# A change to a kernel

A Trainium2 kernel in raw Bass. Each change is traced through the code before it is run; then its result is given, and at the end why.

## The inputs

The reference program's inputs, by name, type and shape:

~~~text
x: float32 [64, 256, 256]
ctx_1024: float32 [64, 77, 256]
g_xattn: float32 [1]
g_ffn: float32 [1]
L0_xattn_Wq: float32 [256, 256]
L0_xattn_Wkv: float32 [256, 512]
L0_xattn_Wfc: float32 [256, 256]
L0_xattn_fc_b: float32 [256]
L0_xattn_qn_w: float32 [64]
L0_xattn_kn_w: float32 [64]
L0_ffn_Wr: float32 [8, 256]
L0_ffn_We: float32 [8, 256, 256]
~~~

## The kernel

This version passes the check below. Parts that the changes do not touch are left out, as marked.

~~~python
from contextlib import ExitStack
import concourse.bass as bass
from concourse import mybir
F32 = mybir.dt.float32
F32R = mybir.dt.float32r
BF16 = mybir.dt.bfloat16
ALU = mybir.AluOpType
ACT = mybir.ActivationFunctionType
AX = mybir.AxisListType
P = 128
B, LQ, D = 64, 256, 256
LK = 77
H, DH = 4, 64
E, TOPK = 8, 2
CAP = int(LQ * TOPK / E * 1.5) + 1
EPS = 1e-5
KC = D // P
BP = 2
PAIRS = B // BP
SUB = LQ // P
T = BP * SUB
TOK = T * P
HK = H * LK
PC = -(-HK // P)
SPLIT_TERMS = ((0, 0), (0, 1), (1, 0))
BIG = 3.0e38
V_BLOCKS = ((0, 0), (1, 0), (1, 1), (2, 1))
def v_pieces():
    for h in range(H):
        row = h * LK
        while row < (h + 1) * LK:
            c = row // P
            end = min((h + 1) * LK, (c + 1) * P)
            yield V_BLOCKS.index((c, h // 2)), row - c * P, row - h * LK, end - row, h
            row = end
class Pair:
    def __init__(self, j, c):
        self.n = 2 * j + c
        self.half = j + c // 2
        self.parity = c % 2
class Signal:
    def __init__(self, sem, per_pair, unit=1):
        self.sem, self.per_pair, self.unit = sem, per_pair, unit
    def at(self, pair, k=None):
        return (pair.n * self.per_pair + (self.per_pair if k is None else k)) * self.unit
    def before(self, pair, back=1):
        n = pair.n - (back - 1)
        if isinstance(n, int):
            n = max(n, 0)
        return n * (self.per_pair * self.unit)
def build(nc, x, ctx_in, g_xattn, g_ffn, Wq, Wkv, Wfc, fc_b, qn_w, kn_w, Wr, We, out):
    es = ExitStack()
    with es:
        def sb(name, shape, dt=F32):
            return es.enter_context(nc.sbuf_tensor(name, shape, dt))
        def bank(name):
            return es.enter_context(nc.psum_tensor(name, [P, 512], F32))
        def sem(name):
            return es.enter_context(nc.semaphore(name))
        def sig(name, per_pair, unit=1):
            return Signal(sem(name), per_pair, unit)
# ... lines 62 to 65 left out
        before = sb("before", [P, P], BF16)
# ... lines 67 to 96 left out
        kn = sb("kn", [LK, BP, D])
        kd = sb("kd", [P, BP, KC, 2, LK])
        v_nat = sb("v_nat", [LK, 2 * BP, D], F32R)
        vf = sb("vf", [P, 2 * BP, len(V_BLOCKS), P], F32R)
        qT = sb("qT", [P, KC, TOK])
        q_sq = sb("q_sq", [P, SUB, SUB * D])
        q_ss = sb("q_ss", [P, T * H])
        q_ve = sb("q_ve", [P, T * H])
        q_r = sb("q_r", [P, T, H])
        s_max = sb("s_max", [P, T, H])
        s_bias = sb("s_bias", [P, T, H])
        probs = sb("probs", [P, T, PC * P])
        p_sum = sb("p_sum", [P, T, H])
# ... lines 110 to 129 left out
        both = sb("both", [P, T, E], BF16)
# ... lines 131 to 139 left out
        a_sum = sb("a_sum", [P, 2, D])
        y = sb("y", [P, T, D])
        bkA, bkB, bkC, bkD, bkE, bkF = (bank(f"bk{c}") for c in "ABCDEF")
        bkM = [bank("bkM0"), bank("bkM1")]
        cT_psum = bkE[:, 0:KC * BP * LK]
        kT_psum = bkD[:, 0:BP * KC * LK].rearrange("p (b m k) -> p b m k", b=BP, m=KC)
        lgT_ps = bkC[0:2 * E, :]
        lg_ps = bkC[:, 0:T * 2 * E].rearrange("p (t a e) -> p t a e", a=2, e=E)
        pos_ps = bkC[:, T * 2 * E:T * 3 * E]
        front_banks = [bkA, bkB]
        front_banks_in_fill = [bkM[0], bkM[1]]
        kv_bank = [bkD, bkE]
        s_bank = [bkA, bkB, bkD, bkE]
        o_bank = [bkF, bkC]
        fc_bank = [bkA, bkB]
        x2T_bank = [bkF, bkC]
        ROUTE_HALF, GAP_STEP, ROUTE_STEPS = 7, 9, 14
        w_in = sem("w_in")
        stage_in = [sem(f"stage_in{n}") for n in range(6)]
        stage_used = sem("stage_used")
        const_ready = sem("const_ready")
        tanh_ready = sem("tanh_ready")
        hi_ready = sem("hi_ready")
        setup_v = sem("setup_v")
        waits_alone = sem("waits_alone")
# ... lines 165 to 183 left out
        V_PIECES = list(v_pieces())
# ... lines 185 to 187 left out
        kn_done = sig("kn_done", BP)
        kT_ps = sig("kT_ps", 1)
        kd_done = sig("kd_done", 2)
        q_ps = sig("q_ps", SUB)
        q_sq_done = sig("q_sq_done", SUB)
        q_nat_done = sig("q_nat_done", SUB)
        q_ss_done = sig("q_ss_done", SUB)
        qT_ps = sig("qT_ps", SUB)
        qT_done = sig("qT_done", SUB)
        q_ve_done = sig("q_ve_done", SUB)
        q_r_done = sig("q_r_done", SUB)
        s_ps = sig("s_ps", T)
        s_max_done = sig("s_max_done", T)
        s_bias_done = sig("s_bias_done", T)
        exp_done = sig("exp_done", T)
        p_inv_done = sig("p_inv_done", T)
        probs_done = sig("probs_done", T)
        pT_ps = sig("pT_ps", T)
        pT_hi = sig("pT_hi", T)
        pT_lo = sig("pT_lo", T)
        o_ps = sig("o_ps", BP)
        o_hi = sig("o_hi", BP)
        o_lo = sig("o_lo", BP)
        fc_ps = sig("fc_ps", 2)
        x1_done = sig("x1_done", 2)
        stats2_done = sig("stats2_done", T)
# ... lines 214 to 226 left out
        GATE_STEPS = 8
        gate_chain = sig("gate_chain", GATE_STEPS)
        pos_done = sig("pos_done", 1)
        CH = T * E // 2
# ... lines 231 to 235 left out
        def chunked(a, n):
            return a.rearrange("p (k f) -> p k f", f=n)
        weights = [
            (chunked(stage[:, 0, KC * D:3 * KC * D], 2 * D), Wkv.rearrange("(k p) f -> p k f", p=P), None, wkv),
            (chunked(stage[:, 0, 0:KC * D], D), Wq.rearrange("(k p) f -> p k f", p=P), None, wq),
            (chunked(stage[:, 0, 3 * KC * D:4 * KC * D], D), Wfc.rearrange("(k p) f -> p k f", p=P),
             tanh_g[:, 0:1], wfc),
            (stage_r[:], Wr.rearrange("e (k p) -> p k e", p=P), None,
             wr[:].rearrange("p k a e -> p a k e")),
        ] + [(chunked(stage[:, 1 - k], D), We[:, k * P:(k + 1) * P, :].rearrange("e p f -> p e f"),
              tanh_g[:, 1:2], we[:, :, k].rearrange("p a (e f) -> p a e f", f=D)) for k in range(KC)]
        FRONT_WEIGHTS = 4
        UNGATED = 2
        STAGE0_USERS = 3
        SLOTS = T * E // 2
        def v_cols(b):
            return kv_bank[b][0:LK, D:2 * D]
        def p_chunks(t):
            return s_bank[t][:, 0:PC * P].rearrange("p (c q) -> p c q", c=PC)
        def o_half(b):
            return o_bank[b][:].rearrange("p (m q) -> p m q", m=KC)
        def front_bank(f, i):
            return (front_banks_in_fill if f.n == 1 else front_banks)[i]
        def qT_half(f, i):
            return front_bank(f, i)[:].rearrange("p (m c) -> p m c", m=KC)
        def product(out, pairs):
            terms = [(l[a], r[b]) for l, r in pairs for a, b in SPLIT_TERMS]
            for i, (l, r) in enumerate(terms):
                mm = nc.tensor.matmul(out, l, r, start=(i == 0), stop=(i == len(terms) - 1))
            return mm
        ZEROS, BIAS_G, SETUP_V = 3, 4, 5
        def tile_before_last(m, t):
            other = y_done[(t + 2) % T]
            return other.before(m) if t < 2 else other.at(m)
        LEAD = 2
        def chunk_of(k, m, p):
            c = k + LEAD
            return (m, c) if c < SLOTS else (p, c - SLOTS)
        def pipeline(engine, fill, step):
            def pair(n):
                return Pair(0, n) if n < PAIRS else None
            fill()
            for n in range(PAIRS):
                step(pair(n), pair(n + 1), pair(n + 2), pair(n + 3))
        block = es.enter_context(nc.Block())
        @block.sync
        def _(sp):
            def load(pair):
                for used in (xb_done, xn1_done, cT_ps):
                    sp.wait_ge(used.sem, used.before(pair, 2))
                    sp.sem_inc(waits_alone, 1)
                sp.dma_start(ctx_sb[:, pair.parity], ctx_v[pair.n]).then_inc(ctx_sem[pair.parity], 16)
                sp.dma_start(x_sb[:, pair.parity].rearrange("p (b s) d -> p b (s d)", b=BP),
                             x_v[pair.n]).then_inc(x_in[pair.parity], 16)
            def load_weights(ns):
                for n in ns:
                    view, src = weights[n][0:2]
                    if n == len(weights) - 1:
                        sp.wait_ge(stage_used, STAGE0_USERS)
                    if src.shape[-1] == E:
                        with nc.allow_non_contiguous_dma("router weights, once"):
                            for k in range(KC):
                                sp.dma_start(view[:, k], src[:, k]).then_inc(stage_in[n], 16)
                    else:
                        sp.dma_start(view, src).then_inc(stage_in[n], 16)
            load(Pair(0, 0))
            load_weights(range(UNGATED))
            with nc.allow_non_contiguous_dma("small one-time loads"):
                for dst, src in ((tanh_g[:, 0:1], g_xattn.partition_broadcast(P)),
                                 (tanh_g[:, 1:2], g_ffn.partition_broadcast(P)),
                                 (bias_bc[:], fc_b.partition_broadcast(P)),
                                 (qk_w[0:DH, 0:1], qn_w.rearrange("(d o) -> d o", o=1)),
                                 (qk_w[DH:P, 0:1], qn_w.rearrange("(d o) -> d o", o=1)),
                                 (qk_w[0:DH, 1:2], kn_w.rearrange("(d o) -> d o", o=1)),
                                 (qk_w[DH:P, 1:2], kn_w.rearrange("(d o) -> d o", o=1))):
                    sp.dma_start(dst, src).then_inc(w_in, 16)
            load_weights(range(UNGATED, FRONT_WEIGHTS))
            load(Pair(0, 1))
            load_weights(range(FRONT_WEIGHTS, len(weights)))
            def put_v(f):
                sp.wait_ge(v_lo.sem, v_lo.at(f))
                sp.sem_inc(waits_alone, 1)
                sp.wait_ge(o_ps.sem, o_ps.before(f))
                sp.sem_inc(waits_alone, 1)
                for block, row, k, n, h in V_PIECES:
                    sp.dma_start(vf[row:row + n, :, block, (h % 2) * DH:(h % 2 + 1) * DH].bitcast(F32),
                                 v_nat[k:k + n, :, h * DH:(h + 1) * DH].bitcast(F32)).then_inc(v_put.sem, 16)
            def store(pair, b):
                for t in range(b * SUB, (b + 1) * SUB):
                    sp.wait_ge(y_done[t].sem, y_done[t].at(pair))
                    sp.sem_inc(waits_alone, 1)
                sp.dma_start(out_v[pair.n][:, b], y[:, b * SUB:(b + 1) * SUB].rearrange("p s d -> p (s d)")
                             ).then_inc(y_out[b].sem, 16)
            def step(m, p, f, ahead):
                if ahead:
                    load(ahead)
                if f:
                    put_v(f)
                store(m, 0)
                store(m, 1)
            def fill():
                put_v(Pair(0, 0))
                load(Pair(0, 2))
                put_v(Pair(0, 1))
# ... lines 340 to 343 left out
        def _(pool):
# ... lines 345 to 357 left out
            def pow_m_half(dst, src, n, parts):
                return nc.gpsimd.tensor_tensor(dst, src, minus_half[0:parts, 0:n], ALU.pow)
            def ln1(f):
                pool.wait_ge(var1_done.sem, var1_done.at(f))
                pool.wait_ge(xn1_done.sem, xn1_done.before(f))
                pow_m_half(rstd1[:], ve1[:], T, P).then_inc(rstd1_done.sem, 1)
            def make_xb(f, t):
                pool.wait_ge(setup_v, BIAS_G)
                pool.wait_ge(x1_done.sem, x1_done.before(f))
                nc.gpsimd.tensor_tensor(xb[:, t], x_sb[:, f.parity, t], bias_g[:], ALU.add
                                        ).then_inc(xb_done.sem, 1)
            def ln2(p):
                pool.wait_ge(var2_done.sem, var2_done.at(p))
                pool.wait_ge(xn2_done.sem, xn2_done.before(p))
                pow_m_half(rstd2[:], ve2[:], T, P).then_inc(rstd2_done.sem, 1)
            def k_rsqrt(f):
                pool.wait_ge(k_ss_done.sem, k_ss_done.at(f))
                pow_m_half(k_r[:], k_ve[:], BP * H, LK).then_inc(k_r_done.sem, 1)
            def q_rsqrt(f, i):
                pool.wait_ge(q_ve_done.sem, q_ve_done.at(f, i + 1))
                half = slice(i * SUB * H, (i + 1) * SUB * H)
                pow_m_half(q_r[:].rearrange("p t h -> p (t h)")[:, half], q_ve[:, half], SUB * H, P
                           ).then_inc(q_r_done.sem, 1)
            def normalise(f, t):
                pool.wait_ge(p_inv_done.sem, p_inv_done.at(f, t + 1))
                pr = probs[:, t, 0:HK].rearrange("p (h k) -> p h k", k=LK)
                nc.gpsimd.tensor_tensor(pr, pr, p_inv[:, t].unsqueeze(2).to_broadcast([P, H, LK]), ALU.mult
                                        ).then_inc(probs_done.sem, 1)
# ... lines 386 to 425 left out
            def first_round(f, g):
                ln1(f)
                k_rsqrt(f)
                make_xb(f, 0)
                ln1(g)
                q_rsqrt(f, 0)
                q_rsqrt(f, 1)
                for t in (1, 3, 2):
                    make_xb(f, t)
                for t in range(T):
                    normalise(f, t)
            def second_round(p, f):
                k_rsqrt(f)
                ln2(p)
                q_rsqrt(f, 0)
                q_rsqrt(f, 1)
                for t in range(T):
                    make_xb(f, t)
                for t in range(T):
                    normalise(f, t)
            def fill():
                first_round(Pair(0, 0), Pair(0, 1))
                second_round(Pair(0, 0), Pair(0, 1))
            def step(m, p, f, ahead):
                slots(m, p, f)
            pipeline(pool, fill, step)
        @block.scalar
        def _(act):
            def gates():
                act.wait_ge(w_in, 16 * 7)
                nc.scalar.activation(tanh_g[:], tanh_g[:], ACT.Tanh).then_inc(tanh_ready, 1)
                act.wait_ge(tanh_ready, 1)
            def weights_hi(ns):
                for n in ns:
                    view, src, scale, w = weights[n]
                    act.wait_ge(stage_in[n], 16 * (KC if src.shape[-1] == E else 1))
                    if scale is None:
                        nc.scalar.activation(w[:, 0], view, ACT.Copy).then_inc(hi_ready, 1)
                    else:
                        nc.scalar.activation(w[:, 0], view, ACT.Copy, scale=scale).then_inc(hi_ready, 1)
            def copy(dst, src, **kw):
                return nc.scalar.activation(dst, src, ACT.Copy, **kw)
            def ln1(f):
                act.wait_ge(shift1_done.sem, shift1_done.at(f))
                act.wait_ge(xT_ps.sem, xT_ps.before(f))
                act.wait_ge(qT_ps.sem, qT_ps.before(f))
                for t in range(T):
                    nc.scalar.activation(xn1[:, t], x_sb[:, f.parity, t], ACT.Identity,
                                         scale=rstd1[:, t:t + 1], bias=shift1[:, t:t + 1]
                                         ).then_inc(xn1_done.sem, 1)
            def ln2(p):
                act.wait_ge(shift2_done.sem, shift2_done.at(p))
                act.wait_ge(x2T_ps.sem, x2T_ps.before(p))
                for t in range(T):
                    nc.scalar.activation(xn2[:, t], x1[:, p.parity, t], ACT.Identity,
                                         scale=rstd2[:, t:t + 1], bias=shift2[:, t:t + 1]
                                         ).then_inc(xn2_done.sem, 1)
            def ctx_hi(f):
                act.wait_ge(cT_ps.sem, cT_ps.at(f))
                act.wait_ge(kv_ps.sem, kv_ps.before(f))
                copy(cT[:, 0], cT_psum.rearrange("p (k c) -> p k c", k=KC)).then_inc(cT_hi.sem, 1)
            def xT_part(f, k):
                act.wait_ge(xT_ps.sem, xT_ps.at(f, k + 1))
                act.wait_ge(q_ps.sem, q_ps.before(f))
                copy(xT[:, 0, k], front_bank(f, k)[:]).then_inc(xT_hi.sem, 1)
            def kv(f, b):
                act.wait_ge(kv_ps.sem, kv_ps.at(f, b + 1))
                act.wait_ge(k_ss_done.sem, k_ss_done.before(f))
                nc.scalar.activation(k_sq[:, b], kv_bank[b][0:LK, 0:D], ACT.Square
                                     ).then_inc(k_sq_done.sem, 1)
                act.wait_ge(v_put.sem, v_put.before(f))
                copy(v_nat[:, b], v_cols(b)).then_inc(v_hi.sem, 1)
            def q(f, i):
                act.wait_ge(q_ps.sem, q_ps.at(f, i + 1))
                act.wait_ge(q_ss_done.sem, q_ss_done.before(f))
                nc.scalar.activation(q_sq[:, i], front_bank(f, i)[:], ACT.Square).then_inc(q_sq_done.sem, 1)
                act.wait_ge(xT_ps.sem, xT_ps.at(f))
                copy(q_nat[:, 2 * i:2 * i + 2], front_bank(f, i)[:].rearrange("p (t d) -> p t d", d=D)
                     ).then_inc(q_nat_done.sem, 1)
            def q_part(f, i):
                act.wait_ge(qT_ps.sem, qT_ps.at(f, i + 1))
                act.wait_ge(s_ps.sem, s_ps.before(f))
                copy(qT[:, :, i * LQ:(i + 1) * LQ], qT_half(f, i)).then_inc(qT_done.sem, 1)
            def k_part(f):
                act.wait_ge(kT_ps.sem, kT_ps.at(f))
                act.wait_ge(s_ps.sem, s_ps.before(f))
                for j in range(2):
                    h = slice(j * DH, (j + 1) * DH)
                    copy(kd[h, :, :, j], kT_psum[h], scale=qk_w[h, 2:3]).then_inc(kd_done.sem, 1)
            def exps(f, t):
                act.wait_ge(s_bias_done.sem, s_bias_done.at(f, t + 1))
                if t == 0:
                    act.wait_ge(pT_ps.sem, pT_ps.before(f))
                for h in range(H):
                    ins = nc.scalar.activation(probs[:, t, h * LK:(h + 1) * LK],
                                               s_bank[t][:, h * LK:(h + 1) * LK], ACT.Exp,
                                               scale=q_r[:, t, h:h + 1], bias=s_bias[:, t, h:h + 1],
                                               accum_out=p_sum[:, t, h:h + 1])
                ins.then_inc(exp_done.sem, 1)
            def pT_part(f, t):
                act.wait_ge(pT_ps.sem, pT_ps.at(f, t + 1))
                act.wait_ge(o_ps.sem, o_ps.before(f))
                copy(pT[:, 0, t // SUB, :, t % SUB], p_chunks(t)).then_inc(pT_hi.sem, 1)
            def o_part(f, b):
                act.wait_ge(o_ps.sem, o_ps.at(f, b + 1))
                act.wait_ge(fc_ps.sem, fc_ps.before(f))
                copy(oT[:, 0, :, b * LQ:(b + 1) * LQ], o_half(b)).then_inc(o_hi.sem, 1)
            def x2T_part(p, k):
                act.wait_ge(x2T_ps.sem, x2T_ps.at(p, k + 1))
                act.wait_ge(moe_ps.sem, moe_ps.before(p, 2))
                act.wait_ge(lg_done.sem, lg_done.before(p, 2))
                copy(x2T[:, p.parity, 0, k], x2T_bank[k][:]).then_inc(x2T_hi.sem, 1)
            def logits(p):
                act.wait_ge(lgT_ready.sem, lgT_ready.at(p))
                act.wait_ge(lg_done.sem, lg_done.before(p))
                copy(lgT[:], lgT_ps).then_inc(lgT_copied.sem, 1)
            def router_exp(p):
                act.wait_ge(top2.sem, top2.at(p, GAP_STEP))
                act.wait_ge(gate_chain.sem, gate_chain.before(p))
                nc.scalar.activation(egap[:], gap[:], ACT.Exp).then_inc(egap_done.sem, 1)
            def experts(m, c):
                t = c // (E // 2)
                act.wait_ge(moe_ps.sem, moe_ps.at(m, c + 1))
                act.wait_ge(gate_chain.sem, gate_chain.at(m))
                act.wait_ge(y_done[(t + 2) % T].sem, tile_before_last(m, t))
                for i in range(2):
                    e = 2 * (c % (E // 2)) + i
                    ins = nc.scalar.activation(a_out[:, t % 2, (e // 4) * 2 + i],
                                               bkM[1][:, i * D:(i + 1) * D], ACT.Copy,
                                               scale=gate[:, m.parity, t, e:e + 1])
                ins.then_inc(a_ready.sem, 1)
            def chunk(k, m, p):
                pair, c = chunk_of(k, m, p)
                if pair:
                    experts(pair, c)
# ... lines 561 to 672 left out
            def fill():
                first_round(Pair(0, 0), Pair(0, 1))
                second_round(Pair(0, 0), Pair(0, 1))
            def step(m, p, f, ahead):
                for k in range(SLOTS):
                    slot(k, m, p, f)
            pipeline(act, fill, step)
        @block.vector
        def _(dve):
            dve.memset(kd[:].rearrange("p b c d e -> p (b c d e)"), 0.0).then_inc(setup_v, 1)
            dve.memset(vf[:].bitcast(F32).rearrange("p a b c -> p (a b c)"), 0.0).then_inc(setup_v, 1)
            dve.memset(probs[:, :, HK:PC * P], 0.0).then_inc(setup_v, 1)
            def gated_constants():
                dve.wait_ge(tanh_ready, 1)
                nc.vector.tensor_scalar(bias_g[:], bias_bc[:], tanh_g[:, 0:1], None, ALU.mult
                                        ).then_inc(setup_v, 1)
                nc.vector.scalar_tensor_tensor(out=qk_w[:, 2:3], in0=qk_w[:, 0:1], scalar=float(DH) ** -0.5,
                                               in1=qk_w[:, 1:2], op0=ALU.mult, op1=ALU.mult
                                               ).then_inc(setup_v, 1)
            def weights_lo(ns):
                for n in ns:
                    view, _, scale, w = weights[n]
                    dve.wait_ge(hi_ready, n + 1)
                    if scale is None:
                        nc.vector.tensor_tensor(w[:, 1], view, w[:, 0].bitcast(F32), ALU.subtract
                                                ).then_inc(stage_used, 1)
                    else:
                        nc.vector.scalar_tensor_tensor(out=w[:, 1], in0=view, scalar=scale,
                                                       in1=w[:, 0].bitcast(F32), op0=ALU.mult,
                                                       op1=ALU.subtract).then_inc(stage_used, 1)
            def expert_lo(k, ep):
                n = FRONT_WEIGHTS + k
                dve.wait_ge(hi_ready, n + 1)
                pair = slice(ep * 2 * D, (ep + 1) * 2 * D)
                nc.vector.scalar_tensor_tensor(out=we[:, 1, k, pair], in0=stage[:, 1 - k, pair],
                                               scalar=tanh_g[:, 1:2], in1=we[:, 0, k, pair].bitcast(F32),
                                               op0=ALU.mult, op1=ALU.subtract).then_inc(stage_used, 1)
            def lo(dst, src, hi):
                return nc.vector.tensor_tensor(dst, src, hi.bitcast(F32), ALU.subtract)
            def layernorm_stats(pair, src, stats, mv, ve, stats_done, var_done, tiles):
                for t in tiles:
                    nc.vector.bn_stats(stats[:, t], src[:, t]).then_inc(stats_done.sem, 1)
                for t in tiles:
                    dve.wait_ge(stats_done.sem, stats_done.at(pair, t + 1))
                    dve.sem_inc(waits_alone, 1)
                    nc.vector.bn_aggr(mv[:, t], stats[:, t]).then_inc(var_done.sem, 1)
                if tiles[-1] == T - 1:
                    dve.wait_ge(var_done.sem, var_done.at(pair, T))
                    nc.vector.tensor_scalar(ve[:], mv[:, :, 1], EPS, None, ALU.add).then_inc(var_done.sem, 1)
            def ln1(f):
                dve.wait_ge(x_in[f.parity], 16 * f.half + 16)
                dve.wait_ge(xn1_done.sem, xn1_done.before(f))
                layernorm_stats(f, x_sb[:, f.parity], stats1, mv1, ve1, stats1_done, var1_done, range(T))
            def shift(mv, rstd, dst):
                return nc.vector.scalar_tensor_tensor(out=dst, in0=mv[:, :, 0], scalar=-1.0, in1=rstd[:],
                                                      op0=ALU.mult, op1=ALU.mult)
            def ln1_shift(f):
                dve.wait_ge(rstd1_done.sem, rstd1_done.at(f))
                shift(mv1, rstd1, shift1[:]).then_inc(shift1_done.sem, 1)
            def ln2_shift(p):
                dve.wait_ge(rstd2_done.sem, rstd2_done.at(p))
                shift(mv2, rstd2, shift2[:]).then_inc(shift2_done.sem, 1)
            def residual(p, i):
                dve.wait_ge(fc_ps.sem, fc_ps.at(p, i + 1))
                dve.wait_ge(xb_done.sem, xb_done.at(p))
                if i == 0:
                    dve.wait_ge(xn2_done.sem, xn2_done.before(p))
                dve.wait_ge(v_added.sem, v_added.before(p, 2))
                ts = slice(2 * i, 2 * i + 2)
                nc.vector.tensor_tensor(x1[:, p.parity, ts], fc_bank[i][:].rearrange("p (t d) -> p t d", d=D),
                                        xb[:, ts], ALU.add).then_inc(x1_done.sem, 1)
                dve.wait_ge(x1_done.sem, x1_done.at(p, i + 1))
                layernorm_stats(p, x1[:, p.parity], stats2, mv2, ve2, stats2_done, var2_done,
                                range(2 * i, 2 * i + 2))
            def ctx_lo(f):
                dve.wait_ge(cT_hi.sem, cT_hi.at(f))
                lo(cT[:, 1], cT_psum.rearrange("p (k c) -> p k c", k=KC), cT[:, 0]).then_inc(cT_lo.sem, 1)
            def xT_part(f, k):
                dve.wait_ge(xT_hi.sem, xT_hi.at(f, k + 1))
                lo(xT[:, 1, k], front_bank(f, k)[:], xT[:, 0, k]).then_inc(xT_lo.sem, 1)
            def kv(f, b):
                dve.wait_ge(k_sq_done.sem, k_sq_done.at(f, b + 1))
                nc.vector.tensor_reduce(k_ss[:, b * H:(b + 1) * H], k_sq[:, b].rearrange("k (h d) -> k h d", d=DH),
                                        AX.X, ALU.add).then_inc(k_ss_done.sem, 1)
                dve.wait_ge(v_hi.sem, v_hi.at(f, b + 1))
                lo(v_nat[:, BP + b], v_cols(b), v_nat[:, b]).then_inc(v_lo.sem, 1)
                if b == BP - 1:
                    dve.wait_ge(k_ss_done.sem, k_ss_done.at(f, BP))
                    nc.vector.tensor_scalar(k_ve[:], k_ss[:], 1.0 / DH, EPS, ALU.mult, ALU.add
                                            ).then_inc(k_ss_done.sem, 1)
            def k_scale(f):
                dve.wait_ge(k_r_done.sem, k_r_done.at(f))
                for b in range(BP):
                    nc.vector.tensor_tensor(
                        kn[:, b].rearrange("k (h d) -> k h d", d=DH),
                        kv_bank[b][0:LK, 0:D].rearrange("k (h d) -> k h d", d=DH),
                        k_r[:, b * H:(b + 1) * H].unsqueeze(2).to_broadcast([LK, H, DH]), ALU.mult
                    ).then_inc(kn_done.sem, 1)
            def q_sums(f, i):
                dve.wait_ge(q_sq_done.sem, q_sq_done.at(f, i + 1))
                dve.wait_ge(q_ve_done.sem, q_ve_done.before(f))
                nc.vector.tensor_reduce(q_ss[:, i * SUB * H:(i + 1) * SUB * H],
                                        q_sq[:, i].rearrange("p (g d) -> p g d", d=DH), AX.X, ALU.add
                                        ).then_inc(q_ss_done.sem, 1)
            def q_mean(f, i):
                dve.wait_ge(q_ss_done.sem, q_ss_done.at(f, i + 1))
                dve.wait_ge(q_r_done.sem, q_r_done.before(f))
                dve.wait_ge(exp_done.sem, exp_done.before(f))
                half = slice(i * SUB * H, (i + 1) * SUB * H)
                nc.vector.tensor_scalar(q_ve[:, half], q_ss[:, half], 1.0 / DH, EPS, ALU.mult, ALU.add
                                        ).then_inc(q_ve_done.sem, 1)
            def row_max(f, t):
                dve.wait_ge(s_ps.sem, s_ps.at(f, t + 1))
                dve.wait_ge(exp_done.sem, exp_done.before(f))
                nc.vector.tensor_reduce(s_max[:, t], s_bank[t][:, 0:HK].rearrange("p (h k) -> p h k", k=LK),
                                        AX.X, ALU.max).then_inc(s_max_done.sem, 1)
                dve.wait_ge(s_max_done.sem, s_max_done.at(f, t + 1))
                dve.wait_ge(q_r_done.sem, q_r_done.at(f, t // SUB + 1))
                nc.vector.scalar_tensor_tensor(out=s_bias[:, t], in0=s_max[:, t], scalar=-1.0, in1=q_r[:, t],
                                               op0=ALU.mult, op1=ALU.mult).then_inc(s_bias_done.sem, 1)
            def inverse(f, t):
                dve.wait_ge(exp_done.sem, exp_done.at(f, t + 1))
                nc.vector.reciprocal(p_inv[:, t], p_sum[:, t]).then_inc(p_inv_done.sem, 1)
            def pT_part(f, t):
                dve.wait_ge(pT_hi.sem, pT_hi.at(f, t + 1))
                lo(pT[:, 1, t // SUB, :, t % SUB], p_chunks(t), pT[:, 0, t // SUB, :, t % SUB]
                   ).then_inc(pT_lo.sem, 1)
            def o_part(f, b):
                dve.wait_ge(o_hi.sem, o_hi.at(f, b + 1))
                batch = slice(b * LQ, (b + 1) * LQ)
                lo(oT[:, 1, :, batch], o_half(b), oT[:, 0, :, batch]).then_inc(o_lo.sem, 1)
            def x2T_part(p, k):
                dve.wait_ge(x2T_hi.sem, x2T_hi.at(p, k + 1))
                lo(x2T[:, p.parity, 1, k], x2T_bank[k][:], x2T[:, p.parity, 0, k]).then_inc(x2T_lo.sem, 1)
            def route(p, i):
                steps = [0 if i == 0 else ROUTE_HALF]
                def after():
                    dve.wait_ge(top2.sem, top2.at(p, steps[0]))
                def did(ins):
                    steps[0] += 1
                    ins.then_inc(top2.sem, 1)
                def bc(a):
                    return a.unsqueeze(2).to_broadcast([P, T, E])
                weight = first_weight[:].unsqueeze(1).to_broadcast([P, T, E])
                if i == 0:
                    dve.wait_ge(lg_done.sem, lg_done.at(p))
                    dve.wait_ge(gate_chain.sem, gate_chain.before(p))
                    dve.wait_ge(pos_done.sem, pos_done.before(p))
                    nc.vector.tensor_copy(lg_lo[:], lg_ps[:, :, 1]).then_inc(lg_lo_done.sem, 1)
                    dve.wait_ge(lg_lo_done.sem, lg_lo_done.at(p))
                    did(nc.vector.tensor_tensor(lg[:], lg_ps[:, :, 0], lg_lo[:], ALU.add))
                cur = (lg, lg2)[i]
                after()
                did(nc.vector.tensor_reduce(top[:, i], cur[:], AX.X, ALU.max))
                after()
                if i == 1:
                    did(nc.vector.tensor_tensor(gap[:], top[:, 1], top[:, 0], ALU.subtract))
                    assert steps[0] == GAP_STEP
                did(nc.vector.tensor_tensor(eq[:], cur[:], bc(top[:, i]), ALU.is_ge))
                after()
                did(nc.vector.tensor_tensor(rank[:], eq[:], weight, ALU.mult))
                after()
                did(nc.vector.tensor_reduce(first[:], rank[:], AX.X, ALU.max))
                after()
                did(nc.vector.tensor_tensor(mask[:, i], rank[:], bc(first[:]), ALU.is_equal))
                after()
                if i == 0:
                    did(nc.vector.scalar_tensor_tensor(out=lg2[:], in0=mask[:, 0], scalar=-BIG,
                                                       in1=lg[:], op0=ALU.mult, op1=ALU.add))
                else:
                    did(nc.vector.tensor_tensor(both[:], mask[:, 0], mask[:, 1], ALU.add))
                assert steps[0] == (ROUTE_HALF, ROUTE_STEPS)[i]
            def gates(p):
                def did(ins):
                    ins.then_inc(gate_chain.sem, 1)
                def bc(a):
                    return a.unsqueeze(2).to_broadcast([P, T, E])
# ... lines 850 to 860 left out
            def kept_gates(p):
                dve.wait_ge(gate_chain.sem, gate_chain.at(p, 6))
                dve.wait_ge(pos_done.sem, pos_done.at(p))
                dve.wait_ge(v_added.sem, v_added.before(p, 2))
                dve.wait_ge(a_ready.sem, a_ready.before(p, 2))
                for b in range(BP):
                    nc.vector.scalar_tensor_tensor(
                        out=gate[:, p.parity, b * SUB:(b + 1) * SUB],
                        in0=pos_ps.rearrange("p (s b e) -> p b s e", s=SUB, b=BP)[:, b], scalar=float(CAP),
                        in1=g_all[:, b * SUB:(b + 1) * SUB], op0=ALU.is_lt, op1=ALU.mult
                    ).then_inc(gate_chain.sem, 1)
# ... lines 872 to 887 left out
            def chunk(k, m, p):
                pair, c = chunk_of(k, m, p)
                if pair:
                    experts(pair, c)
            def slot(k, m, p, f):
# ... lines 893 to 929 left out
                if k == 7 and f:
                    q_sums(f, 1)
                    q_mean(f, 1)
                if k == 8:
                    chunk(k, m, p)
                if k == 9:
                    if f:
                        row_max(f, 0)
                    if p:
                        route(p, 0)
                    if f:
                        row_max(f, 1)
                        row_max(f, 2)
                        inverse(f, 0)
                if k == 10:
                    chunk(k, m, p)
                    if f:
                        row_max(f, 3)
                        inverse(f, 1)
                if k == 11:
                    if p:
                        route(p, 1)
                    if f:
                        inverse(f, 2)
                if k == 12:
                    chunk(k, m, p)
                    if f:
                        inverse(f, 3)
                if k == 13 and f:
                    pT_part(f, 0)
# ... lines 960 to 991 left out
            def second_round(p, f):
# ... lines 993 to 1001 left out
                q_sums(f, 1)
                q_mean(f, 1)
                ln2_shift(p)
                for ep in range(E // 2):
                    expert_lo(0, ep)
                expert_lo(1, 0)
                expert_lo(1, 1)
                x2T_part(p, 0)
                x2T_part(p, 1)
                row_max(f, 0)
                expert_lo(1, 2)
                expert_lo(1, 3)
                for t in range(1, T):
                    row_max(f, t)
                inverse(f, 0)
                route(p, 0)
                inverse(f, 1)
                route(p, 1)
                inverse(f, 2)
                inverse(f, 3)
                gates(p)
                for t in range(T):
                    pT_part(f, t)
                kept_gates(p)
                experts(p, 0)
                o_part(f, 0)
            def fill():
                first_round(Pair(0, 0), Pair(0, 1))
                second_round(Pair(0, 0), Pair(0, 1))
            def step(m, p, f, ahead):
                for k in range(SLOTS):
                    slot(k, m, p, f)
            pipeline(dve, fill, step)
        @block.tensor
        def _(pe):
            pe.wait_ge(const_ready, 4 + E + 3)
            def moe(m, c):
                t, ep = c // (E // 2), c % (E // 2)
                if c == 0:
                    pe.wait_ge(stage_used, FRONT_WEIGHTS + KC * (E // 2))
                    pe.wait_ge(x2T_lo.sem, x2T_lo.at(m))
                if c % 2 == 0:
                    pe.wait_ge(v_added.sem, v_added.at(m, c))
                else:
                    pe.wait_ge(a_ready.sem, a_ready.at(m, c // 2))
                lhs = x2T[:, m.parity]
                product(bkM[c % 2][:], [
                    ([lhs[:, a, k, t * P:(t + 1) * P] for a in range(2)],
                     [we[:, a, k, ep * 512:(ep + 1) * 512] for a in range(2)]) for k in range(KC)]).then_inc(moe_ps.sem, 1)
            def fc(p, i):
                pe.wait_ge(o_lo.sem, o_lo.at(p, i + 1))
                for t in range(2 * i, 2 * i + 2):
                    mm = product(fc_bank[i][:, (t % 2) * D:(t % 2 + 1) * D], [
                        ([oT[:, a, m, t * P:(t + 1) * P] for a in range(2)],
                         [wfc[:, a, m] for a in range(2)]) for m in range(KC)])
                mm.then_inc(fc_ps.sem, 1)
            def ctx_transpose(f):
                pe.wait_ge(ctx_sem[f.parity], 16 * f.half + 16)
                pe.wait_ge(pT_lo.sem, pT_lo.before(f))
                for k in range(KC):
                    for b in range(BP):
                        c0 = (k * BP + b) * LK
                        tr = pe.transpose(cT_psum[:, c0:c0 + LK], ctx_sb[:, f.parity, b, k * P:(k + 1) * P],
                                          ident[0:LK, 0:LK])
                tr.then_inc(cT_ps.sem, 1)
            def x_transpose(f):
                pe.wait_ge(xn1_done.sem, xn1_done.at(f))
                if f.n != 1:
                    pe.wait_ge(x1_done.sem, x1_done.before(f))
                for k in range(KC):
                    for t in range(T):
                        tr = pe.transpose(front_bank(f, k)[:, t * P:(t + 1) * P], xn1[:, t, k * P:(k + 1) * P],
                                          ident[:])
                    tr.then_inc(xT_ps.sem, 1)
            def kv(f, b):
                pe.wait_ge(cT_lo.sem, cT_lo.at(f))
                product(kv_bank[b][0:LK, :], [
                    ([cT[:, a, k, b * LK:(b + 1) * LK] for a in range(2)],
                     [wkv[:, a, k] for a in range(2)]) for k in range(KC)]).then_inc(kv_ps.sem, 1)
            def q(f, i):
                pe.wait_ge(xT_lo.sem, xT_lo.at(f))
                for t in range(2 * i, 2 * i + 2):
                    mm = product(front_bank(f, i)[:, (t % 2) * D:(t % 2 + 1) * D], [
                        ([xT[:, a, k, t * P:(t + 1) * P] for a in range(2)],
                         [wq[:, a, k] for a in range(2)]) for k in range(KC)])
                mm.then_inc(q_ps.sem, 1)
            def q_transpose(f, i):
                pe.wait_ge(q_nat_done.sem, q_nat_done.at(f, i + 1))
                pe.wait_ge(q_sq_done.sem, q_sq_done.at(f, i + 1))
                for m in range(KC):
                    for j in range(SUB):
                        tr = pe.transpose(qT_half(f, i)[:, m, j * P:(j + 1) * P],
                                          q_nat[:, 2 * i + j, m * P:(m + 1) * P], ident[:])
                tr.then_inc(qT_ps.sem, 1)
            def k_transpose(f):
                pe.wait_ge(kn_done.sem, kn_done.at(f))
                for b in range(BP):
                    for m in range(KC):
                        tr = pe.transpose(kT_psum[:, b, m], kn[:, b, m * P:(m + 1) * P], ident[0:LK, 0:LK])
                tr.then_inc(kT_ps.sem, 1)
            def scores(f, t):
                pe.wait_ge(kd_done.sem, kd_done.at(f))
                pe.wait_ge(qT_done.sem, qT_done.at(f, 1 if t == 0 else SUB))
                for m in range(KC):
                    mm = pe.matmul(s_bank[t][:, m * 2 * LK:(m + 1) * 2 * LK], qT[:, m, t * P:(t + 1) * P],
                                   kd[:, t // SUB, m].rearrange("p j k -> p (j k)"), start=True, stop=True)
                mm.then_inc(s_ps.sem, 1)
            def p_transpose(f, t):
                pe.wait_ge(probs_done.sem, probs_done.at(f, t + 1))
                for c in range(PC):
                    tr = pe.transpose(s_bank[t][:, c * P:(c + 1) * P], probs[:, t, c * P:(c + 1) * P], ident[:])
                tr.then_inc(pT_ps.sem, 1)
            def attend(f, m, b, p):
                if m == 0:
                    pe.wait_ge(v_put.sem, v_put.at(f))
                    pe.wait_ge(pT_lo.sem, pT_lo.at(f, SUB * (b + 1)))
                    if p and b == 0:
                        pe.wait_ge(x2T_lo.sem, x2T_lo.at(p))
                    elif p:
                        pe.wait_ge(gate_chain.sem, gate_chain.at(p))
                mm = product(o_bank[b][:, m * LQ:(m + 1) * LQ], [
                    ([vf[:, a * BP + b, block] for a in range(2)],
                     [pT[:, a, b, c].rearrange("k s q -> k (s q)") for a in range(2)])
                    for block, (c, heads) in enumerate(V_BLOCKS) if heads == m])
                if m == KC - 1:
                    mm.then_inc(o_ps.sem, 1)
            def x2_transpose(p, k):
                pe.wait_ge(xn2_done.sem, xn2_done.at(p))
                pe.wait_ge(o_lo.sem, o_lo.at(p))
                for t in range(T):
                    tr = pe.transpose(x2T_bank[k][:, t * P:(t + 1) * P], xn2[:, t, k * P:(k + 1) * P],
                                      ident[:])
                tr.then_inc(x2T_ps.sem, 1)
            def logits(p):
                pe.wait_ge(x2T_lo.sem, x2T_lo.at(p))
                for k in range(KC):
                    for a in range(2):
                        mm = pe.matmul(lgT_ps, wr[:, k].rearrange("p a e -> p (a e)"), x2T[:, p.parity, a, k],
                                       start=(k == 0 and a == 0), stop=(k == KC - 1 and a == 1))
                mm.then_inc(lgT_ready.sem, 1)
            def logits_transpose(p):
                pe.wait_ge(lgT_copied.sem, lgT_copied.at(p))
                pe.sem_inc(waits_alone, 1)
                for t in range(T):
                    tr = pe.transpose(lg_ps[:, t].rearrange("p a e -> p (a e)"), lgT[:, t * P:(t + 1) * P],
                                      ident[0:2 * E, 0:2 * E])
                tr.then_inc(lg_done.sem, 1)
            def positions(p):
                pe.wait_ge(top2.sem, top2.at(p))
                mk = both[:].rearrange("p (b s) e -> p s b e", s=SUB)
                pe.matmul(pos_ps[:, 0:BP * E], before[:], mk[:, 0], start=True, stop=False)
                pe.matmul(pos_ps[:, 0:BP * E], before[:], mk[:, 1], start=False, stop=True)
                pe.matmul(pos_ps[:, BP * E:], upto[:], mk[:, 0], start=True, stop=False)
                pe.matmul(pos_ps[:, BP * E:], before[:], mk[:, 1], start=False, stop=True).then_inc(pos_done.sem, 1)
            def slot(k, m, p, f):
                pair, c = chunk_of(k, m, p)
# ... lines 1158 to 1175 left out
                if k == 6 and f:
                    k_transpose(f)
                    q_transpose(f, 0)
                    q(f, 1)
                if k == 7:
                    if f:
                        q_transpose(f, 1)
                    if p:
                        logits(p)
                if k == 8:
                    if f:
                        scores(f, 0)
                    if p:
                        logits_transpose(p)
                if k == 9 and f:
                    scores(f, 1)
                    scores(f, 2)
                    scores(f, 3)
                if k == 13:
                    if p:
                        positions(p)
                    if f:
                        p_transpose(f, 0)
                        p_transpose(f, 1)
                if k == 14 and f:
                    if f.n > 0:
                        p_transpose(f, 2)
                        p_transpose(f, 3)
# ... lines 1204 to 1208 left out
            def keep_busy(n):
                for _ in range(n):
                    pe.matmul(bkF[:], wkv[:, 0, 0, 0:P], wkv[:, 0, 0], start=True, stop=True)
            def first_round(f, g):
                for k in range(SLOTS):
                    if k == 1:
                        for _ in range(17):
                            pe.matmul(bkF[:, 0:P], ident[:], ident[:], start=True, stop=True)
                    if k == 2:
                        pe.wait_ge(stage_used, 1)
# ... lines 1219 to 1232 left out
                    if k == 13:
                        x_transpose(g)
                        for t in range(T):
                            keep_busy(3)
                            p_transpose(f, t)
                    else:
                        slot(k, None, None, f)
                ctx_transpose(g)
            def second_round(p, f):
                q(f, 0)
                kv(f, 0)
                kv(f, 1)
                pe.wait_ge(stage_used, FRONT_WEIGHTS)
                fc(p, 0)
                fc(p, 1)
                q(f, 1)
                q_transpose(f, 0)
                k_transpose(f)
                q_transpose(f, 1)
                x2_transpose(p, 0)
                x2_transpose(p, 1)
                scores(f, 0)
                logits(p)
                for t in range(1, T):
                    scores(f, t)
                logits_transpose(p)
                moe(p, 0)
                moe(p, 1)
                for t in range(T):
                    p_transpose(f, t)
                positions(p)
                for b in range(BP):
                    attend(f, 0, b, p)
                    attend(f, 1, b, p)
            def fill():
                first_round(Pair(0, 0), Pair(0, 1))
                second_round(Pair(0, 0), Pair(0, 1))
            def step(m, p, f, ahead):
                for k in range(SLOTS):
                    slot(k, m, p, f)
            pipeline(pe, fill, step)
INPUTS = ["x", "ctx_1024", "g_xattn", "g_ffn", "L0_xattn_Wq", "L0_xattn_Wkv", "L0_xattn_Wfc",
          "L0_xattn_fc_b", "L0_xattn_qn_w", "L0_xattn_kn_w", "L0_ffn_Wr", "L0_ffn_We"]
def kernel(**inputs):
# ... lines 1277 to 1281 left out
    for name in INPUTS:
        a = np.ascontiguousarray(inputs[name])
        arrays[f"in_{name}"] = a
        args.append(nc.dram_tensor(f"in_{name}", a.shape, mybir.dt.from_np(a.dtype), kind="ExternalInput").ap())
    out = nc.dram_tensor("out", (B, LQ, D), F32, kind="ExternalOutput").ap()
    build(nc, *args, out)
    result = run_bass_kernel_spmd(nc, [arrays], core_ids=[0])
    return result.results[0]["out"]
~~~

## The check

Each version is built for the chip and then run in the instruction-level simulator with its race detector on. The run must end, and the outputs must be finite and agree with the reference within bounds. A version can fail by a data race, a semaphore race, a deadlock, NaN or inf, wrong values, a read of memory that it has not written, or a refusal by the build. The simulator fills memory that was never written with NaN and refuses most reads of bytes that still belong to an earlier tile.

## Change 1, to the kernel above

~~~diff
--- before.py
+++ after.py
@@ -197,8 +197,8 @@
         q_ve_done = sig("q_ve_done", SUB)
         q_r_done = sig("q_r_done", SUB)
         s_ps = sig("s_ps", T)
-        s_max_done = sig("s_max_done", T)
-        s_bias_done = sig("s_bias_done", T)
+        s_max_done = sig("s_max_done", 2 * BP)
+        s_bias_done = sig("s_bias_done", BP)
         exp_done = sig("exp_done", T)
         p_inv_done = sig("p_inv_done", T)
         probs_done = sig("probs_done", T)
@@ -250,6 +250,9 @@
         SLOTS = T * E // 2
         def v_cols(b):
             return kv_bank[b][0:LK, D:2 * D]
+        def head_scores(t, j):
+            cols = t % SUB * 2 * LK
+            return s_bank[t // SUB * SUB + j][:, cols:cols + 2 * LK].rearrange("p (m k) -> p m k", m=KC)
         def p_chunks(t):
             return s_bank[t][:, 0:PC * P].rearrange("p (c q) -> p c q", c=PC)
         def o_half(b):
@@ -513,12 +516,12 @@
                     h = slice(j * DH, (j + 1) * DH)
                     copy(kd[h, :, :, j], kT_psum[h], scale=qk_w[h, 2:3]).then_inc(kd_done.sem, 1)
             def exps(f, t):
-                act.wait_ge(s_bias_done.sem, s_bias_done.at(f, t + 1))
+                act.wait_ge(s_bias_done.sem, s_bias_done.at(f, t // SUB + 1))
                 if t == 0:
                     act.wait_ge(pT_ps.sem, pT_ps.before(f))
                 for h in range(H):
                     ins = nc.scalar.activation(probs[:, t, h * LK:(h + 1) * LK],
-                                               s_bank[t][:, h * LK:(h + 1) * LK], ACT.Exp,
+                                               head_scores(t, h % 2)[:, h // 2], ACT.Exp,
                                                scale=q_r[:, t, h:h + 1], bias=s_bias[:, t, h:h + 1],
                                                accum_out=p_sum[:, t, h:h + 1])
                 ins.then_inc(exp_done.sem, 1)
@@ -781,14 +784,18 @@
                 half = slice(i * SUB * H, (i + 1) * SUB * H)
                 nc.vector.tensor_scalar(q_ve[:, half], q_ss[:, half], 1.0 / DH, EPS, ALU.mult, ALU.add
                                         ).then_inc(q_ve_done.sem, 1)
-            def row_max(f, t):
-                dve.wait_ge(s_ps.sem, s_ps.at(f, t + 1))
+            def row_max(f, b):
+                dve.wait_ge(s_ps.sem, s_ps.at(f, SUB * (b + 1)))
                 dve.wait_ge(exp_done.sem, exp_done.before(f))
-                nc.vector.tensor_reduce(s_max[:, t], s_bank[t][:, 0:HK].rearrange("p (h k) -> p h k", k=LK),
-                                        AX.X, ALU.max).then_inc(s_max_done.sem, 1)
-                dve.wait_ge(s_max_done.sem, s_max_done.at(f, t + 1))
-                dve.wait_ge(q_r_done.sem, q_r_done.at(f, t // SUB + 1))
-                nc.vector.scalar_tensor_tensor(out=s_bias[:, t], in0=s_max[:, t], scalar=-1.0, in1=q_r[:, t],
+                ts = slice(b * SUB, (b + 1) * SUB)
+                for j in range(2):
+                    nc.vector.tensor_reduce(
+                        s_max[:, ts].rearrange("p t (m j) -> p j t m", j=2)[:, j],
+                        s_bank[b * SUB + j][:, 0:SUB * 2 * LK].rearrange("p (t m k) -> p t m k", t=SUB, m=KC),
+                        AX.X, ALU.max).then_inc(s_max_done.sem, 1)
+                dve.wait_ge(s_max_done.sem, s_max_done.at(f, 2 * (b + 1)))
+                dve.wait_ge(q_r_done.sem, q_r_done.at(f, b + 1))
+                nc.vector.scalar_tensor_tensor(out=s_bias[:, ts], in0=s_max[:, ts], scalar=-1.0, in1=q_r[:, ts],
                                                op0=ALU.mult, op1=ALU.mult).then_inc(s_bias_done.sem, 1)
             def inverse(f, t):
                 dve.wait_ge(exp_done.sem, exp_done.at(f, t + 1))
@@ -939,12 +946,10 @@
                         route(p, 0)
                     if f:
                         row_max(f, 1)
-                        row_max(f, 2)
                         inverse(f, 0)
                 if k == 10:
                     chunk(k, m, p)
                     if f:
-                        row_max(f, 3)
                         inverse(f, 1)
                 if k == 11:
                     if p:
@@ -1011,8 +1016,7 @@
                 row_max(f, 0)
                 expert_lo(1, 2)
                 expert_lo(1, 3)
-                for t in range(1, T):
-                    row_max(f, t)
+                row_max(f, 1)
                 inverse(f, 0)
                 route(p, 0)
                 inverse(f, 1)
@@ -1101,13 +1105,16 @@
                 tr.then_inc(kT_ps.sem, 1)
             def scores(f, t):
                 pe.wait_ge(kd_done.sem, kd_done.at(f))
-                pe.wait_ge(qT_done.sem, qT_done.at(f, 1 if t == 0 else SUB))
+                pe.wait_ge(qT_done.sem, qT_done.at(f, t // SUB + 1))
                 for m in range(KC):
-                    mm = pe.matmul(s_bank[t][:, m * 2 * LK:(m + 1) * 2 * LK], qT[:, m, t * P:(t + 1) * P],
-                                   kd[:, t // SUB, m].rearrange("p j k -> p (j k)"), start=True, stop=True)
+                    for j in range(2):
+                        h = slice(j * DH, (j + 1) * DH)
+                        mm = pe.matmul(head_scores(t, j)[:, m], qT[h, m, t * P:(t + 1) * P], kd[h, t // SUB, m, j],
+                                       start=True, stop=True)
                 mm.then_inc(s_ps.sem, 1)
             def p_transpose(f, t):
                 pe.wait_ge(probs_done.sem, probs_done.at(f, t + 1))
+                pe.wait_ge(exp_done.sem, exp_done.at(f, t // SUB * SUB + SUB))
                 for c in range(PC):
                     tr = pe.transpose(s_bank[t][:, c * P:(c + 1) * P], probs[:, t, c * P:(c + 1) * P], ident[:])
                 tr.then_inc(pT_ps.sem, 1)
@@ -1185,10 +1192,10 @@
                 if k == 8:
                     if f:
                         scores(f, 0)
+                        scores(f, 1)
                     if p:
                         logits_transpose(p)
                 if k == 9 and f:
-                    scores(f, 1)
                     scores(f, 2)
                     scores(f, 3)
                 if k == 13:
@@ -1252,8 +1259,9 @@
                 x2_transpose(p, 0)
                 x2_transpose(p, 1)
                 scores(f, 0)
+                scores(f, 1)
                 logits(p)
-                for t in range(1, T):
+                for t in range(SUB, T):
                     scores(f, t)
                 logits_transpose(p)
                 moe(p, 0)
~~~

### Trace

1. The hunks, in order.
   - `s_max_done` goes from 4 to 2*BP = 4 per pair. `s_bias_done` goes from 4 to 2.
   - New `head_scores(t, j)`: bank `s_bank[t//2*2+j]`, columns `t%2*154` to +154, viewed as (m, k).
   - `exps` waits `s_bias_done.at(f, t//2+1)` and reads `head_scores(t, h%2)[:, h//2]`.
   - `row_max(f, b)` covers two tiles, with two reduces over two banks and one bias op.
   - DVE slots 9 and 10 and `second_round` make two `row_max` calls instead of four.
   - `scores` waits `qT_done.at(f, t//SUB+1)` and issues four K=64 matmuls over two banks.
   - `p_transpose` gains a wait on `exp_done`.
   - PE slots 8 and 9 and `second_round` move `scores(f,1)` next to `scores(f,0)`.

2. Head mapping. `qT[h, m]` with rows j*64 to j*64+63 of chunk m holds features m*128+j*64, which is head 2m+j. `kd[h, b, m, j]` is where `k_part` puts the same head, through `copy(kd[h, :, :, j], kT_psum[h], ...)`. The output goes to bank j of the pair, block m. `exps` reads h%2 = j and h//2 = m. For h=3, t=1: bank index 1, columns 154+77 to 154+154, matching the write for m=1, j=1. Values agree.

3. `row_max` shapes. The input is 0:308 viewed as t=2, m=2, k=77. The output is `s_max[:, ts]` viewed as "p t (m j)" at j, shape [P,2,2] with h=2m+j. Tile t=2 is column 0 of banks D and E, matching `t%2`. One PSUM input per reduce is legal for VectorE. The two reduces cover all eight statistics before the bias op.

4. Semaphore counts. `row_max(f,0)` raises `s_max_done` by 2 and waits `at(f,2)`. `row_max(f,1)` waits `at(f,4)`. The total is 4 per pair. `s_bias_done` rises to 1 and then 2, and `exps` waits 1 for t=0,1 and 2 for t=2,3. `s_ps` is still 4 per pair, and `row_max` waits for 2 and then 4. The counts close.

5. Do the K=64 matmuls break a PSUM rule? j=0 uses rows 0-63 and j=1 uses rows 64-127. The Trainium skill's PSUM page says different row tiles must not access one bank at the same time. Here j=0 goes only to bank A (or D) and j=1 only to bank B (or E), and t=1 repeats the same pairing. Each output is one matmul with `start=True`, so clearing the written bits of a neighbouring finished block loses no sum. Each output is 77 fp32 wide, within a bank.

6. Does `p_transpose(f,0)` overwrite scores still needed? It writes columns 0:384 of bank A, which also holds tile 1's heads 0 and 2. The new wait is `exp_done.at(f, 0+2)`, so exps of tiles 0 and 1 have finished. For t=3 it waits for 4. `exps(f,1)` needs `s_bias_done`, and only pT of the previous pair, so the new wait forms no cycle. DVE has read the banks before the bias that those exps wait for. Closed by that line.

7. ACT and DVE on one bank: `exps(f,0)` reads A and B after the bias op, which itself waits for both reduces of banks A and B. `row_max(f,1)` touches D and E. `exps(f,2)` starts after its bias. No overlap between these two.

8. Banks D and E under `scores(f,2)`. It now also writes E. D held `kT_psum`, and `kd_done` covers its reads. The K half of E was read by `k_scale`, ordered through `kn_done`, `k_transpose` and `k_part`. Whether the V reads precede `k_scale` on DVE is in the omitted slot code. However, `s_ps` for E was already reached one tile later with no extra wait in between, so nothing on the printed lines newly exposes E.

9. Banks A and B under `scores(f,0)`: who last used bank B? For `f.n != 1`, `front_bank(f,1)` is bkB. `q_transpose(f,1)`, at k=7 in `slot`, writes `qT_half(f,1)`, which fills bkB. ACT `q_part(f,1)` reads it with `copy(qT[:, :, i*LQ:(i+1)*LQ], qT_half(f, i))` and raises `qT_done` to `at(f,2)`.
   At k=8, `scores(f,0)` waits `qT_done.at(f, 0//2+1)` = `at(f,1)`. For pair 0 that is value 1, reached by `q_part(0,0)` alone. Its second matmul (m=0, j=1) writes `head_scores(0,1)`, which is `s_bank[1]` = bkB, columns 0:77.
   The old code wrote only bkA for t=0. It waited for SUB = 2 from t=1 on, although tile 1's data needs only half 0, so that wait guarded bkB.

10. Does another wait cover it? The only other one in `scores` is `kd_done.at(f)`, raised by `k_part(f)` on ACT. It would cover the read only if `q_part(f,1)` stood before `k_part(f)` on ACT. That order is in the omitted `slot` and `first_round` lines. In `slot`, PE issues `k_transpose(f)` and `q_transpose(f,0)` at k=6, then `q(f,1)`, and `q_transpose(f,1)` only at k=7. An ACT order following its producers puts `k_part` first. The old weaker wait for t=0 also had a use only if `q_part(f,1)` could still be pending.
   PE's in-order issue after `q_transpose(f,1)` orders write after write, but not ACT's read. The printed waits leave the write to bkB unordered against that read, in pair 0 and every pair from 2 on.

11. Pair 1 uses bkM for its front banks, so its `q_part(1,1)` does not read bkB. Its earlier fc contents in bkB are read by `residual`, and `x2_transpose` waits `xn2_done.at(p)` before `scores(f,0)` on PE. That closes pair 1.

12. Weighing. Mapping, counts, row tiles and the transpose hazard close. What remains is bkB: PE writes it after `qT_done.at(f,1)`, while ACT may still be copying the second half of q transposed out of it. The first place is pair 0. An overlap would also collide in the bank and could corrupt q, but the race detector should object first. The residual doubt is the unseen ACT order of `k_part` and `q_part(f,1)`. The forecast is a data race.

Verdict before the run: it fails with a data race (chance of passing: 17 in 100).

### Result

The version failed with a data race.

~~~text
PsumBankConflict: PSUM bank conflict (core 0): PE WRITE(bkB) and the earlier Activation READ(bkB) both use PSUM bank 1, partitions 0-31, and nothing orders them: the earlier instruction is Activation instruction #24 and engine PE is only synchronized with Activation instructions through #23.
Prior Instruction I-3731 : ACT Activation wait:S[s_ps]>=0 out=[dt.float32@qT_set+256:[[1024, 128], [512, 2], [1, 256]]] in=[dt.float32@bkB_set:[[512, 128], [1, 512]], 0, 1, 0] func=ActivationFunctionType.Copy  update:S[qT_done]++1
Current Instruction I-15508 :  PE Matmult out=[dt.float32@bkB_set:[[512, 128], [1, 77]]] in=[dt.float32@kd_set+39501:[[616, 64], [1, 77]], dt.float32@qT_set+65536:[[1024, 64], [1, 128]]] start_tensor_calc=True stop_tensor_calc=True tile_size=(64, 128) tile_position=(64, 0) 
~~~

## Trying a fix

Steps 9 and 10 found it. The prior is `q_part(0,1)`, Activation #24, reading bkB into `qT_set+256`; `tile_position=(64, 0)` with 77 output columns is `scores(0,0)` at m=0, j=1. PE is synchronized through #23. Both tiles of the first half need both `qT_done` increments.

~~~diff
--- before.py
+++ after.py
@@ -1106,5 +1106,5 @@
             def scores(f, t):
                 pe.wait_ge(kd_done.sem, kd_done.at(f))
-                pe.wait_ge(qT_done.sem, qT_done.at(f, t // SUB + 1))
+                pe.wait_ge(qT_done.sem, qT_done.at(f))
                 for m in range(KC):
                     for j in range(2):
~~~

`qT_done.at(f)` is 2 for pair 0 and counts `q_part(f,1)`, so every write of bkB by `scores` follows that read. Its producer `q_transpose(f,1)` stands earlier on PE, so the printed lines form no cycle. The left-out ACT order could still hide one, and the 64-row matmuls have not yet passed the check. Banks D and E appear closed: `kv` on DVE reads V before `k_scale` can start. Passing is likely. Chance of passing: 87 in 100.

The patched version passed the check.

The run confirms that waiting for both `qT_done` increments removes the reported race; the patched version was not run on a chip. It cures the fault, since the first write of bkB now follows `q_part(f,1)`. Given up is the overlap of that copy with `scores(f,0)` and `scores(f,1)`, also in pair 1, where the copy reads bkM1. The split of the scores by head stays. No run tested the added `exp_done` wait alone.

## Why change 1 failed

The deciding rule is on the PSUM page of the Trainium skill: a TensorE write and a ScalarE read on one bank and quadrant must be ordered. Before the change tile 0 wrote only bkA, and `1 if t == 0 else SUB` held tile 1 back from bkB. A chip would be harmed if the two overlap, by a collision or an overwritten q (not run).

The trace in hindsight. The forecast was right. Step 9 decided it, and it holds.

Step 10 left open whether `k_part` precedes `q_part(f,1)` on ACT, an order in left-out lines. The message settles it for pair 0: PE has passed `kd_done.at(f)` and is still not synchronized with the copy, so `k_part` stands before it. For pairs from 2 on the failing run gave no result.

Step 8 is wrong that only left-out code shows whether the V reads precede `k_scale`. The printed lines order them: on DVE both V subtractions, one in `kv(f, 0)` and one in `kv(f, 1)`, are issued before the `tensor_scalar` into `k_ve`, `k_rsqrt` waits for `k_ss_done.at(f)`, which counts that instruction, and `k_scale` waits for `k_r_done.at(f)`. Each V subtraction also waits for ACT's V copy through `v_hi`. The step's conclusion on bkE holds. The patched version still writes bkE first in `scores(f, 2)`, and the check accepted it.

To carry over. When a matmul's output is spread over more PSUM banks, list for each newly written bank the last accesses by other engines, and check that the waits before the first write, direct or through other instructions, order it after those accesses as well as after the production of the operands.
